# A change to a kernel

A Trainium2 kernel in raw Bass. Each change is traced through the code before it is run; then its result is given, and at the end why.

## The inputs

From the reference program:

~~~python
kernel_name = 'mk_adj_resnorm_d2_adj_512_10e2f9'
_drawn_inputs = setup_inputs
def setup_inputs(seed: int = 0):
    np.random.seed(seed)
    _w = jnp.asarray
    def _rec_inputs():
        import jax
        import jax.numpy as jnp
        _gk = jax.random.key(seed)
        x = -0.0005207 + 1.001 * jax.random.normal(jax.random.fold_in(_gk, 1), (16, 1024, 512), jnp.float32)
        _w = (1.0 + jnp.arange(1024, dtype=jnp.float32)) ** -0.5
        _w = _w / _w.mean()
        _pij = jnp.clip(0.015625 * _w[:, None] * _w[None, :], 0.0, 1.0)
        _a = jax.random.uniform(jax.random.fold_in(_gk, 2), (16, 1024, 1024)) < _pij
        _a = jnp.logical_or(_a, jnp.eye(1024, dtype=bool))
        _af = _a.astype(jnp.float32)
        adj = _af
        return x, adj
    x, adj = _rec_inputs()
    def _L0_gnn_setup():
        import jax, jax.numpy as jnp
        import numpy as np
        N = 4096
        F_IN = 512
        UNITS = 64
        HEADS = 8
        NEG_BIG = -10000000000.0
        key = jax.random.key(seed)
        ks = jax.random.split(key, 7)
        X = jax.random.normal(ks[0], (1, N, F_IN), dtype=jnp.float32)
        A = (jax.random.uniform(ks[1], (1, N, N)) < 0.008).astype(jnp.float32)
        A = jnp.maximum(A, jnp.eye(N, dtype=jnp.float32)[None])
        glorot = lambda k, shp: jax.random.uniform(k, shp, jnp.float32, -1.0, 1.0) * jnp.sqrt(6.0 / (shp[-2] + shp[-1]))
        W = glorot(ks[2], (HEADS, F_IN, UNITS))
        b = jnp.zeros((HEADS, UNITS), dtype=jnp.float32)
        a_self = glorot(ks[3], (HEADS, UNITS, 1))[..., 0]
        a_neigh = glorot(ks[4], (HEADS, UNITS, 1))[..., 0]
        return {'X': X, 'A': A, 'W': W, 'b': b, 'a_self': a_self, 'a_neigh': a_neigh}
    _L0_gnn_all = _L0_gnn_setup()
    _L0_gnn_in = {k: v for k, v in _L0_gnn_all.items() if k in ('W', 'b', 'a_self', 'a_neigh', )}
    del _L0_gnn_all
    def _L1_gnn_setup():
        import jax, jax.numpy as jnp
        import numpy as np
        EPS = 1e-06
        key = jax.random.key(seed)
        k1, k2, k3 = jax.random.split(key, 3)
        B, N, F, O = (8, 4096, 512, 512)
        x = jax.random.normal(k1, (B, N, F), dtype=jnp.float32)
        adj = jax.random.uniform(k2, (B, N, N), dtype=jnp.float32)
        W = jax.random.normal(k3, (O, 2 * F), dtype=jnp.float32) * (1.0 / np.sqrt(2 * F))
        return {'x': x, 'adj': adj, 'W': W}
    _L1_gnn_all = _L1_gnn_setup()
    _L1_gnn_in = {k: v for k, v in _L1_gnn_all.items() if k in ('W', )}
    del _L1_gnn_all
    return {
        "x": x,
        "adj": adj,
        "L0_gnn_W": _L0_gnn_in["W"],
        "L0_gnn_b": _L0_gnn_in["b"],
        "L0_gnn_a_self": _L0_gnn_in["a_self"],
        "L0_gnn_a_neigh": _L0_gnn_in["a_neigh"],
        "L1_gnn_W": _L1_gnn_in["W"],
    }
def setup_inputs(seed=0):
    import zlib
    import numpy as np
    out = dict(_drawn_inputs(seed))
    spreads = {'L0_gnn_b': (0.0, 0.1)}
    factors = {}
    for name, (base, spread) in spreads.items():
        noise = np.random.default_rng([zlib.crc32(name.encode()), seed]).standard_normal(out[name].shape)
        drawn = base * np.exp(spread * noise) if base else spread * noise
        out[name] = jnp.asarray(drawn.astype(out[name].dtype))
    for name, factor in factors.items():
        out[name] = (out[name] * factor).astype(out[name].dtype)
    return out
~~~

## The kernel

This version passes the check below. Parts that the changes do not touch are left out, as marked.

~~~python
from contextlib import ExitStack
import concourse.bass as bass
from concourse import mybir
F32 = mybir.dt.float32
F32R = mybir.dt.float32r
BF16 = mybir.dt.bfloat16
F16 = mybir.dt.float16
F8 = mybir.dt.float8e4
U16 = mybir.dt.uint16
ALU = mybir.AluOpType
ACT = mybir.ActivationFunctionType
AX = mybir.AxisListType
P = 128
LN_EPS = 1e-5
DEG_EPS = 1e-6
# ... lines 16 to 21 left out
EDGE = 0x00C0
UPPER_UNIT = 2.0 ** -9
LOWER_UNIT = -2.0
class Signal:
    def __init__(self, sem, per_batch):
        self.sem, self.per_batch = sem, per_batch
    def at(self, batch, count):
        assert 0 < count <= self.per_batch
        return batch * self.per_batch + count
def gat_sage_kernel(nc, x, adj, gat_w, gat_b, gat_self, gat_neigh, sage_w, out):
    B, N, D = x.shape
    H, _, U = gat_w.shape
    T = N // P
    KC = D // P
    HALF = T // 2
    U1 = U + 1
    HU = H * U
    SC = 2 * H
    BANK = 512
    TPB = BANK // P
    QPB = 3
    GROUPS = (T + QPB - 1) // QPB
# ... lines 44 to 54 stand in the diff
    FIRST, SECOND = slice(0, HALF), slice(HALF, T)
    CHAIN = 4 + 4 * T
    with ExitStack() as ctx:
        def sb(name, shape, dt):
            return ctx.enter_context(nc.sbuf_tensor(name, shape, dt))
# ... lines 60 to 66 stand in the diff
        w0l = sb("w0l", [P, KC, HU], F32R)
        wah_wide = sb("wah_wide", [P, (KC - 1) * SC + P], F32R)
        wal_wide = sb("wal_wide", [P, (KC - 1) * SC + P], F32R)
        wah, wal = (w[:, 0:KC * SC].rearrange("p (c n) -> p c n", c=KC) for w in (wah_wide, wal_wide))
        w1h = sb("w1h", [P, 2 * KC, D], F32R)
        w1l = sb("w1l", [P, 2 * KC, D], F32R)
        xs = sb("xs", [P, T, D], F32)
        x1_parts = sb("x1_parts", [P, 2, T, D], F16)
# ... lines 75 to 80 left out
        packed = [parts_at(0), parts_at(2 * T * D - PARTS * PART)]
        val = [[words[:, i, :, :, 0:U1] for i in range(PARTS)] for words in packed]
        val32 = sb("val32", [P, 2, 2, T, U1], F32)
        upper_halves = val32[:].rearrange("p s k t u -> p (s k t u)").bitcast(BF16).rearrange(
            "p (s k t u z) -> p s k t u z", s=2, k=2, t=T, z=2)[:, :, :, :, :, 1]
        lower = sb("lower", [P, T, U1], F32)
# ... lines 87 to 96 stand in the diff
            return words.bitcast(F8).rearrange("p (n k) -> p k n", k=2)[:, 1]
        sc_row = sb("sc_row", [SC, N], F32)
        s_bc = sb("s_bc", [P, 2, N], F32)
        x1t_h = sb("x1t_h", [P, KC, P], F32R)
        x1t_l = sb("x1t_l", [P, KC, P], F32R)
        step = sb("step", [P, STEP_SLOTS, N], U16)
        tail_x = step[:, :, :].rearrange("p s n -> p (s n)").bitcast(F32).rearrange("p (t d) -> p t d", t=HALF)
        mask = sb("mask", [P, MASK_SLOTS, N], U16)
        sc_nat = sb("sc_nat", [P, T, SC], F32)
        nmax16 = sb("nmax16", [SC, 2], F32)
        diag_first = sb("diag_first", [SC, SC], F32)
        diag16 = sb("diag16", [SC, SC], F32)
        nmax = sb("nmax", [P, SC], F32)
# ... lines 110 to 123 left out
        sd1 = sb("sd1", [P, 2], F32)
        rs1 = sb("rs1", [P, 2], F32)
        degc = sb("degc", [P, T], F32)
        warm = sb("warm", [P, 1], F32)
        deg_sum = sb("deg_sum", [P, T], F32)
        eps = sb("eps", [P, 2], F32)
# ... lines 130 to 140 stand in the diff
            "p (c n) -> p c n", c=KC)
        a_bc = z
        prod = y_out
        wa32 = sb("wa32", [P, KC, SC], F32)
        sage_raw = xs[:, :, :].rearrange("p t d -> p (t d)").rearrange("p (c f) -> p c f", c=KC)
        six = ctx.enter_context(nc.psum_tensor("six", [P, 6 * BANK], F32))
        bank = [six[:, k * BANK:(k + 1) * BANK] for k in range(6)]
        pair = ctx.enter_context(nc.psum_tensor("pair", [P, 2 * BANK], F32))
        bank += [pair[:, 0:BANK], pair[:, BANK:2 * BANK]]
        w_in = [sem(f"w_in{k}") for k in range(4)]
        pool_const, consts = sem("pool_const"), sem("consts")
        w_ready, w1_ps, w1_hi, w1_lo, wa_step = (
            sem("w_ready"), sem("w1_ps"), sem("w1_hi"), sem("w1_lo"), sem("wa_step"))
# ... lines 154 to 172 stand in the diff
        sc_f32 = signal("sc_f32", 2)
        nat_ps = signal("nat_ps", 1)
        nat_sb = signal("nat_sb", 1)
        first_max = signal("first_max", 1)
        first_diag = signal("first_diag", 1)
        diag_ok = signal("diag_ok", 1)
# ... lines 179 to 196 left out
        deg_row = signal("deg_row", T)
# ... lines 198 to 208 left out
        agg_ps = signal("agg_ps", 2 * KC)
# ... lines 210 to 218 left out
        res_ok = signal("res_ok", T)
        ln1_mv = signal("ln1_mv", T)
        ln1_sd = signal("ln1_sd", T)
        y_ok = signal("y_ok", T)
        def rows(v):
            return v.rearrange("h u -> (h u)").partition_broadcast(P)
# ... lines 225 to 231 stand in the diff
        block = ctx.enter_context(nc.Block())
        @block.sync
        def _(sp):
            for c in range(KC):
                sp.dma_start(w_raw[:, c, :].rearrange("p (h u) -> p h u", h=H),
                             gat_w[:, col(c), :].rearrange("h p u -> p h u")).then_inc(w_in[0], 16)
            for t in range(HALF):
                sp.dma_start(lead_x[:, t, :], x[0, t * P:(t + 1) * P, :]).then_inc(lead_in[t].sem, 16)
            sp.dma_start(a_bc[:, 0, :], rows(gat_self)).then_inc(w_in[1], 16)
            sp.dma_start(a_bc[:, 1, :], rows(gat_neigh)).then_inc(w_in[1], 16)
            sp.dma_start(bias_bc[:, :], rows(gat_b)).then_inc(w_in[2], 16)
            sp.dma_start(sage_raw, sage_w.rearrange("(c p) f -> p c f", p=P)).then_inc(w_in[3], 16)
            sp.sem_inc(y_stored[0], 16)
            sp.sem_inc(y_stored[1], 16)
            def load_x(b, t):
                sp.dma_start(xs[:, t, :], x[b, t * P:(t + 1) * P, :]).then_inc(x_in[t].sem, 16)
            def load_lead(b, t):
                sp.dma_start(lead_x[:, t, :], x[b, t * P:(t + 1) * P, :]).then_inc(lead_in[t].sem, 16)
# ... lines 250 to 261 stand in the diff
            def store_scores(b, i):
                sp.wait_ge(sc_f32.sem, sc_f32.at(b, i + 1))
                half = slice(i * HALF * P, (i + 1) * HALF * P)
                sp.dma_start(s_dram[:, half], sc_row[0:H, half]).then_inc(s_stored.sem, 16)
            def load_scores(b, h):
                if h >= 2:
                    sp.wait_ge(stepped.sem, stepped.at(b, (h - 1) * T))
                sp.dma_start(s_bc[:, h % 2], s_dram[h].partition_broadcast(P)).then_inc(s_in[h % 2].sem, 16)
            def first_scores(b):
                store_scores(b, 1)
# ... lines 272 to 282 stand in the diff
            for s in range(2):
# ... lines 284 to 303 stand in the diff
                        s = h - 3
                        sp.wait_ge(xt_ps.sem, xt_ps.at(b + 1, 2 * s + 2))
                        stand(sp)
                        load_adj(b + 1, s)
                sp.wait_ge(masked.sem, masked.at(b, H * T))
                stand(sp)
                for t in range(HALF, T):
# ... lines 311 to 327 stand in the diff
                load_scores(B - 1, h)
            for t in range(T):
                store_y(B - 1, t)
            for s in range(2):
                sp.wait_ge(y_stored[s], 16 * (B * T // 2 + 1))
        @block.gpsimd
        def _(pool):
            pool.memset(ident[:], 0.0).then_inc(pool_const, 1)
            pool.wait_ge(pool_const, 1)
# ... lines 337 to 343 stand in the diff
            pool.memset(wah_wide[:].bitcast(F32), 0.0).then_inc(consts, 1)
            pool.memset(wal_wide[:].bitcast(F32), 0.0).then_inc(consts, 1)
            with pool.Fori(0, B) as b:
                def norm(t):
                    if t >= 2:
                        pool.wait_ge(ln0_sum.sem, ln0_sum.at(b, t - 1))
                    pool.tensor_tensor(z[:, t % 2].rearrange("p (h u) -> p h u", h=H), feat[:, t, :, 0:U],
                                       rden[:, t, :].unsqueeze(2).broadcast_to([P, H, U]),
                                       ALU.mult).then_inc(ln0_norm.sem, 1)
# ... lines 353 to 368 left out
        def _(act):
            def copy(o, i, scale=1.0):
                return act.activation(o, i, ACT.Copy, scale=scale)
            for c in range(2 * KC):
                act.wait_ge(w1_ps, c + 1)
                copy(w1h[:, c, :], bank[c % 2][:]).then_inc(w1_hi, 1)
            def x_high(b, t):
# ... lines 376 to 392 stand in the diff
                    if g >= STEP_SLOTS:
                        act.wait_ge(masked.sem, masked.at(b, g - STEP_SLOTS + 1))
                    if jt == 0:
                        loaded = s_in[h % 2]
                        act.wait_ge(loaded.sem, loaded.at(b, 16 * (h // 2 + 1)))
                        stand(act)
                    act.activation(step[:, g % STEP_SLOTS], s_bc[:, h % 2], ACT.Sigmoid, scale=STEP,
                                   bias=n_step[:, jt, h:h + 1]).then_inc(stepped.sem, 1)
                def weight_exp(o, a, k):
                    act.wait_ge(weights_in.sem, weights_in.at(b, 3))
                    act.activation(o, a[:], ACT.Exp, scale=k).then_inc(weights.sem, 1)
                def pack_first_head(tiles):
                    act.wait_ge(val_rest.sem, val_rest.at(b, 1 if tiles.stop == HALF else 2))
                    for i in range(2):
                        copy(packed[0][:, i, :, tiles, 0:U1],
                             upper_halves[:, i, :, tiles]).then_inc(val_packed.sem, 1)
                def pack_head(h):
                    act.wait_ge(val_rest.sem, val_rest.at(b, h + 2))
                    copy(packed[h % 2][:, 0:2].rearrange("p s k t u -> p (s k t) u")[:, :, 0:U1],
# ... lines 412 to 417 left out
                pack_first_head(FIRST)
                for g in range(H * T):
# ... lines 420 to 426 left out
                    if more and g - 9 in TURN_AT:
                        if g - 9 == TURN_AT[0]:
                            act.wait_ge(ft_ps.sem, ft_ps.at(b, T))
                        x_high(b + 1, TURN_AT.index(g - 9))
                def x1_parts_of(t):
                    act.wait_ge(ln0_nb.sem, ln0_nb.at(b, t + 1))
                    act.activation(x1h[:, t, :], xs[:, t, :], ACT.Identity, bias=nb[:, t:t + 1],
                                   scale=rs[:, t:t + 1]).then_inc(x1_hi.sem, 1)
                    act.wait_ge(x1_hi.sem, x1_hi.at(b, t + 1))
                    act.activation(xs[:, t, :], xs[:, t, :], ACT.Identity, bias=nb[:, t:t + 1],
                                   scale=rs[:, t:t + 1]).then_inc(x1_ok.sem, 1)
                def x1t_high(t):
# ... lines 439 to 441 left out
                    copy(x1t_h[:], bank[5][:].rearrange("p (k n) -> p k n", k=KC)).then_inc(x1t_hi.sem, 1)
                for t in range(T):
                    act.wait_ge(ln0_mv.sem, ln0_mv.at(b, t + 1))
                    act.activation(sd[:, t:t + 1], mv[:, t, 1:2], ACT.Sqrt, bias=eps[:, 0:1],
                                   scale=1.0 / X1_SCALE ** 2).then_inc(ln0_sd.sem, 1)
                    x1_parts_of(t)
                    if more and t == 1:
# ... lines 449 to 451 left out
                def agg_high(half):
                    for f in range(KC):
                        act.wait_ge(agg_ps.sem, agg_ps.at(b, half * KC + f + 1))
                        copy(trh[:, f, :], bank[AGG_BANKS[half][f]][:]).then_inc(aggt_hi.sem, 1)
                def by_degree(t):
# ... lines 457 to 461 left out
                    copy(o2s[:, t % 2], bank[2][:], rdeg[:, t:t + 1]).then_inc(o2_sb.sem, 1)
                def ln1_root(t):
                    act.wait_ge(ln1_mv.sem, ln1_mv.at(b, t + 1))
                    act.activation(sd1[:, t % 2:t % 2 + 1], mv1[:, t % 2, 1:2], ACT.Sqrt,
                                   bias=eps[:, 1:2]).then_inc(ln1_sd.sem, 1)
                agg_high(0)
                x1t_high(1)
                for t in range(T):
                    if more and t >= HALF + 1:
# ... lines 471 to 477 stand in the diff
                    if t == HALF - 1:
                        agg_high(1)
                    if t + 2 < T:
                        x1t_high(t + 2)
                    if t >= 1:
# ... lines 483 to 491 stand in the diff
            score_rows(0, 0)
# ... lines 493 to 500 stand in the diff
        @block.vector
        def _(dve):
            dve.wait_ge(w_in[0], 16 * KC)
            dve.tensor_copy(w0h[:], w_raw).then_inc(w_ready, 1)
            dve.wait_ge(w_ready, 1)
            dve.tensor_tensor(w0l[:], w_raw, w0h[:].bitcast(F32), ALU.subtract).then_inc(w_ready, 1)
            dve.wait_ge(w_in[1], 32)
            dve.wait_ge(consts, N_CONST)
            n = 0
            for c in range(KC):
                for k in range(2):
                    dve.tensor_tensor(prod[:, 0], w_raw[:, c, :], a_bc[:, k, :], ALU.mult).then_inc(wa_step, 1)
# ... lines 513 to 521 left out
            for c in range(2 * KC):
                dve.wait_ge(w1_hi, c + 1)
                dve.tensor_tensor(w1l[:, c, :], bank[c % 2][:], w1h[:, c, :].bitcast(F32),
                                  ALU.subtract).then_inc(w1_lo, 1)
            def value_parts(b, h, tiles=slice(0, T)):
                count = 1 if tiles.stop == HALF else h + 2
                n = tiles.stop - tiles.start
                whole, rest = val32[:, 0, :, tiles], val32[:, 1, :, tiles]
# ... lines 530 to 534 left out
                dve.tensor_tensor(whole, feat[:, tiles, h, :].unsqueeze(1).broadcast_to([P, 2, n, U1]),
                                  key_w[:, :, tiles, h:h + 1].to_broadcast([P, 2, n, U1]),
                                  ALU.mult).then_inc(val_f32.sem, 1)
                dve.wait_ge(val_f32.sem, val_f32.at(b, count))
                dve.tensor_tensor(rest, whole, upper_halves[:, 0, :, tiles], ALU.subtract).then_inc(val_rest.sem, 1)
                dve.wait_ge(val_rest.sem, val_rest.at(b, count))
                dve.tensor_tensor(val[h % 2][2][:, :, tiles], rest, upper_halves[:, 1, :, tiles],
                                  ALU.subtract).then_inc(val_p2.sem, 1)
            def head_sums(b, h, k0, k1):
# ... lines 544 to 553 left out
                dve.tensor_tensor(scaled, sums[:, :, :, 1, :], factor, ALU.mult).then_inc(lower_ok.sem, k1 - k0)
                dve.wait_ge(lower_ok.sem, lower_ok.at(b, h * GROUPS + k1))
                dve.tensor_tensor(split(feat[:, q0:q1, h, :]), sums[:, :, :, 0, :], scaled,
                                  ALU.add).then_inc(head_ok.sem, k1 - k0)
            def ones_column(b):
                dve.memset(feat[:, :, :, U:U1], 1.0).then_inc(ones_ok.sem, 1)
            def x_low(b, t):
                dve.wait_ge(xt_hi.sem, xt_hi.at(b, t + 1))
# ... lines 562 to 572 stand in the diff
                                  bias_bc[:].rearrange("p (h u) -> p h u", h=H), ALU.add).then_inc(ft_sb.sem, 1)
            def first_maximum(b):
                dve.wait_ge(sc_f32.sem, sc_f32.at(b, 1))
                dve.tensor_reduce(nmax16[:, 0:1], sc_row[:, 0:HALF * P], AX.X, ALU.max).then_inc(first_max.sem, 1)
                dve.wait_ge(first_max.sem, first_max.at(b, 1))
                dve.tensor_scalar(diag_first[:], ident[0:SC, 0:SC], nmax16[:, 0:1], None,
                                  ALU.mult).then_inc(first_diag.sem, 1)
            def batch(b, more):
# ... lines 581 to 584 left out
                dve.wait_ge(sc_f32.sem, sc_f32.at(b, 2))
                dve.tensor_reduce(nmax16[:, 1:2], sc_row[:, HALF * P:N], AX.X, ALU.max).then_inc(chain.sem, tick())
                dve.wait_ge(chain.sem, chain.at(b, steps[0]))
                dve.wait_ge(first_diag.sem, first_diag.at(b, 1))
                dve.scalar_tensor_tensor(out=diag16[:], in0=ident[0:SC, 0:SC], scalar=nmax16[:, 1:2], in1=diag_first[:],
                                         op0=ALU.mult, op1=ALU.max).then_inc(diag_ok.sem, 1)
                feature_rows(b, 4)
                dve.wait_ge(nat_ps.sem, nat_ps.at(b, 1))
                dve.tensor_copy(sc_nat[:], bank[2][:, 0:T * SC].rearrange("p (t s) -> p t s", t=T)).then_inc(
# ... lines 594 to 596 left out
                dve.tensor_copy(nmax[:], bank[6][:, 0:SC]).then_inc(chain.sem, tick())
                dve.wait_ge(chain.sem, chain.at(b, steps[0]))
                n_of = nmax[:, H:SC].unsqueeze(1).broadcast_to([P, T, H])
                dve.tensor_tensor(dn[:], sc_nat[:, :, H:SC], n_of, ALU.subtract).then_inc(weights_in.sem, 1)
                dve.tensor_tensor(ts[:], sc_nat[:, :, 0:H], n_of, ALU.add).then_inc(chain.sem, tick())
                dve.tensor_scalar(n_step[:], sc_nat[:, :, H:SC], STEP, None, ALU.mult).then_inc(weights_in.sem, 1)
                dve.wait_ge(chain.sem, chain.at(b, steps[0]))
                dve.tensor_scalar(ts_hi[:], ts[:], 0.0, None, ALU.max).then_inc(weights_in.sem, 1)
                for s in range(2):
                    dve.wait_ge(y_stored[s], b * (16 * T // 2) + 16)
                dve.wait_ge(ft_sb.sem, ft_sb.at(b, HALF))
                dve.wait_ge(weights.sem, weights.at(b, 2))
# ... lines 609 to 615 stand in the diff
                    if g >= MASK_SLOTS:
                        h0, j0 = divmod(g - MASK_SLOTS, T)
                        if j0 == T - 1:
                            dve.wait_ge(sums_ps.sem, sums_ps.at(b, (h0 + 1) * GROUPS))
                        else:
                            dve.wait_ge(mask_used.sem, mask_used.at(b, h0 * (T - 1) + j0 + 1))
                    dve.tensor_tensor(mask[:, g % MASK_SLOTS], adj_t[:, jt, :], step[:, g % STEP_SLOTS],
# ... lines 623 to 634 left out
                dve.tensor_scalar(qry_w[:], qry_exp[:], UPPER_UNIT / LOWER_UNIT, None,
                                  ALU.mult).then_inc(qry_ok.sem, 1)
                for g in range(6, H * T):
                    h, jt = divmod(g, T)
                    mask_word(g)
                    if more and g - 7 in TURN_AT:
                        x_low(b + 1, TURN_AT.index(g - 7))
# ... lines 642 to 650 left out
                def last_head_rows(i, tiles):
                    dve.wait_ge(head_ok.sem, head_ok.at(b, (H - 1) * GROUPS + (1 if i == 0 else GROUPS)))
                    dve.reciprocal(rden[:, tiles, H - 1:H].unsqueeze(3),
                                   feat[:, tiles, H - 1:H, U:U1]).then_inc(rden_ok.sem, 1)
                head_sums(b, H - 1, 0, 1)
                last_head_rows(0, slice(0, QPB))
                dve.wait_ge(chain.sem, chain.at(b, steps[0]))
                dve.wait_ge(rden_ok.sem, rden_ok.at(b, 1))
                dve.tensor_tensor(z[:, 0].rearrange("p (h u) -> p h u", h=H), feat[:, 0, :, 0:U],
                                  rden[:, 0, :].unsqueeze(2).broadcast_to([P, H, U]),
                                  ALU.mult).then_inc(ln0_norm.sem, 1)
# ... lines 662 to 666 left out
                def ln0_stats(t):
# ... lines 668 to 670 left out
                    stand(dve)
                    dve.bn_aggr(mv[:, t, :], stats[:, t % 2]).then_inc(ln0_mv.sem, 1)
                def ln0_factors(t):
# ... lines 674 to 676 left out
                    dve.scalar_tensor_tensor(out=nb[:, t:t + 1], in0=mv[:, t, 0:1], scalar=-1.0, in1=rs[:, t:t + 1],
                                             op0=ALU.mult, op1=ALU.mult).then_inc(ln0_nb.sem, 1)
                def x1t_low(t):
                    dve.wait_ge(x1t_hi.sem, x1t_hi.at(b, t + 1))
                    dve.tensor_tensor(x1t_l[:], bank[5][:].rearrange("p (k n) -> p k n", k=KC),
                                      x1t_h[:].bitcast(F32), ALU.subtract).then_inc(x1t_lo.sem, 1)
                ln0_residual(0)
                for t in range(T):
                    ln0_stats(t)
                    if t + 1 < T:
                        ln0_residual(t + 1)
                    ln0_factors(t)
                    if t < 2:
# ... lines 690 to 696 stand in the diff
                    if t == 1:
                        last_head_rows(1, slice(QPB, T))
                    if more and t == 1:
                        first_maximum(b + 1)
                    if more and 2 <= t < 2 + HALF:
# ... lines 702 to 704 left out
                def ln1(t):
                    s = t % 2
                    if t >= 2:
                        dve.wait_ge(y_ok.sem, y_ok.at(b, t - 1))
                    if more and t == T - 1:
# ... lines 710 to 717 stand in the diff
                        x_low(b + 1, T - 1)
                    dve.wait_ge(o_sum.sem, o_sum.at(b, t + 1))
                    dve.scalar_tensor_tensor(out=z[:, s], in0=z[:, s], scalar=0.0, in1=xs[:, t, :],
                                             op0=ALU.max, op1=ALU.add).then_inc(res_ok.sem, 1)
                    dve.wait_ge(res_ok.sem, res_ok.at(b, t + 1))
                    dve.bn_stats(stats[:, s], z[:, s]).then_inc(chain.sem, tick())
                    dve.wait_ge(chain.sem, chain.at(b, steps[0]))
                    stand(dve)
                    dve.bn_aggr(mv1[:, s], stats[:, s]).then_inc(ln1_mv.sem, 1)
                def ln1_end(t):
# ... lines 728 to 732 left out
                    dve.tensor_scalar(y_out[:, s], z[:, s], mv1[:, s, 0:1], rs1[:, s:s + 1],
                                      ALU.subtract, ALU.mult).then_inc(y_ok.sem, 1)
                def agg_low(half):
                    for f in range(KC):
                        dve.wait_ge(aggt_hi.sem, aggt_hi.at(b, half * KC + f + 1))
                        dve.tensor_tensor(trl[:, f, :], bank[AGG_BANKS[half][f]][:], trh[:, f, :].bitcast(F32),
# ... lines 739 to 741 left out
                for t in range(T):
                    if t == HALF - 1:
                        agg_low(1)
                        x1t_low(t + 2)
                    ln1(t)
                    if t + 2 < T and t != HALF - 1:
# ... lines 748 to 756 stand in the diff
            ones_column(0)
            for t in range(HALF):
                x_low(0, t)
            for t in range(HALF):
                feature_rows(0, t)
# ... lines 762 to 769 stand in the diff
        @block.tensor
        def _(pe):
            def mm(o, l, r, start, stop):
                return pe.matmul(o, l, r, start=start, stop=stop, skip_group_check=True)
            pe.wait_ge(consts, 1)
            pe.wait_ge(w_in[3], 16)
            for f in range(2 * KC):
                if f >= 2:
                    pe.wait_ge(w1_lo, f - 1)
                for c in range(KC):
                    ins = pe.transpose(bank[f % 2][:, col(c)], sage_raw[:, c, f * P:(f + 1) * P], ident[:])
                ins.then_inc(w1_ps, 1)
            pe.wait_ge(w1_lo, 2 * KC)
            pe.wait_ge(w_ready, 4)
            pe.wait_ge(consts, N_CONST)
            def split_product(o, lh, ll, rh, rl, first=True, last=True):
                n = len(lh)
                for k in range(n):
                    for i, (a, c) in enumerate(((lh[k], rh[k]), (lh[k], rl[k]), (ll[k], rh[k]))):
                        ins = mm(o, a, c, first and k == 0 and i == 0, last and k == n - 1 and i == 2)
                return ins
            def turn_x(b, t):
                source, landed = (lead_x[:, t], lead_in[t]) if t < HALF else (tail_x[:, t - HALF], tail_in[t - HALF])
                pe.wait_ge(landed.sem, landed.at(b, 16))
                if t % HALF >= 2:
                    pe.wait_ge(xt_lo.sem, xt_lo.at(b, t - 1))
# ... lines 796 to 809 stand in the diff
                    pe.wait_ge(ft_sb.sem, ft_sb.at(b, t - 1))
                c = t % HALF
# ... lines 812 to 827 stand in the diff
                    ins = pe.transpose(bank[2][:, t * SC:(t + 1) * SC], sc_row[:, col(t)], ident[0:SC, 0:SC])
                ins.then_inc(nat_ps.sem, 1)
                pe.wait_ge(diag_ok.sem, diag_ok.at(b, 1))
                mm(bank[6][:, 0:SC], ones16[:], diag16[:], True, True).then_inc(max_ps.sem, 1)
                features(b, 5)
                def key_tile(h, jt, queries):
                    g = h * T + jt
                    pe.wait_ge(masked.sem, masked.at(b, g + 1))
                    stand(pe)
                    words = mask[:, g % MASK_SLOTS]
                    sides = (high_bytes(words), low_bytes(words))
                    for q in queries:
                        k, i = divmod(q, QPB)
                        for kind in range(2):
                            at = (2 * i + kind) * U1
                            for part in range(PARTS):
                                ins = mm(bank[3 * (h % 2) + k][:, at:at + U1],
                                         sides[kind][:, col(q)],
# ... lines 846 to 848 left out
                        if jt == T - 1 and (i == QPB - 1 or q == T - 1):
                            ins.then_inc(sums_ps.sem, 1)
                    if jt < T - 1 and q == T - 1:
                        ins.then_inc(mask_used.sem, 1)
                features(b, 6)
                features(b, 7)
                for h in range(H):
# ... lines 856 to 859 left out
                    for jt in range(T):
                        if more and h * T + jt in TURN_AT:
                            turn_x(b + 1, TURN_AT.index(h * T + jt))
                        if h == 0 and jt == HALF:
                            pe.wait_ge(val_p2.sem, val_p2.at(b, 2))
                            pe.wait_ge(val_packed.sem, val_packed.at(b, 4))
                            stand(pe)
                        if h < H - 1 or jt < T - EARLY:
                            key_tile(h, jt, range(T))
                        elif jt == T - 1:
                            for queries in (range(0, QPB), range(QPB, T)):
# ... lines 871 to 877 stand in the diff
                    features(b + 1, 2)
                    features(b + 1, 3)
                    pe.wait_ge(sc_f32.sem, sc_f32.at(b + 1, 1))
                    pe.wait_ge(ft_sb.sem, ft_sb.at(b + 1, 2))
                    stand(pe)
                def aggregate(half, f, jt, part):
                    r = (x1h, x1l)[part]
                    ins = mm(bank[AGG_BANKS[half][f]][:], r[:, jt, col(f)],
                             low_bytes(adj_t[:, jt])[:, half * HALF * P:(half + 1) * HALF * P],
                             jt == 0 and part == 0, jt == T - 1 and part == 1)
                    if jt == T - 1 and part == 1:
                        ins.then_inc(agg_ps.sem, 1)
                def turn_x1(t):
                    if t >= 1:
                        pe.wait_ge(x1t_lo.sem, x1t_lo.at(b, t))
                    for k in range(KC):
                        ins = pe.transpose(bank[5][:, col(k)], xs[:, t, col(k)], ident[:])
                    ins.then_inc(x1t_ps.sem, 1)
                def own(t):
# ... lines 897 to 899 left out
                    split_product(bank[O1_BANKS[t % 2]][:], [x1t_h[:, k, :] for k in range(KC)],
                                  [x1t_l[:, k, :] for k in range(KC)], [w1h[:, k, :] for k in range(KC)],
                                  [w1l[:, k, :] for k in range(KC)]).then_inc(o1_ps.sem, 1)
                def neighbours(t):
# ... lines 904 to 907 left out
                    at = col(t % HALF)
                    for k in range(KC):
                        if t == HALF:
                            pe.wait_ge(aggt_lo.sem, aggt_lo.at(b, KC + k + 1))
                        ins = split_product(bank[2][:], [trh[:, k, at]], [trl[:, k, at]], [w1h[:, KC + k, :]],
                                            [w1l[:, KC + k, :]], first=k == 0, last=k == KC - 1)
                    ins.then_inc(o2_ps.sem, 1)
                def aggregate_first(jt, part):
                    part_ok = (x1_hi, x1_lo)[part]
                    pe.wait_ge(part_ok.sem, part_ok.at(b, jt + 1))
                    stand(pe)
# ... lines 919 to 922 left out
                for jt in range(T):
                    aggregate_first(jt, 0)
                    aggregate_first(jt, 1)
                    if jt == 1:
                        if more:
# ... lines 928 to 934 left out
                for t in range(T):
                    if t < 2:
                        pe.wait_ge(aggt_lo.sem, aggt_lo.at(b, t + 1))
                        stand(pe)
                        for jt in range(T):
                            for part in range(2):
                                aggregate(1, 2 + t, jt, part)
                    neighbours(t)
                    if t + 1 < T:
                        own(t + 1)
# ... lines 945 to 971 stand in the diff
_INS = ["x", "adj", "L0_gnn_W", "L0_gnn_b", "L0_gnn_a_self", "L0_gnn_a_neigh", "L1_gnn_W"]
def kernel(**inputs):
    import numpy as _np
    import concourse.bacc as _bacc
    from concourse import mybir as _mybir
# ... lines 977 to 987 left out
~~~

## The check

Each version is built for the chip and then run in the instruction-level simulator with its race detector on. The run must end, and the outputs must be finite and agree with the reference within bounds. A version can fail by a data race, a semaphore race, a deadlock, NaN or inf, wrong values, a read of memory that it has not written, or a refusal by the build. The simulator fills memory that was never written with NaN and refuses most reads of bytes that still belong to an earlier tile.

## Change 1, to the kernel above

~~~diff
--- before.py
+++ after.py
@@ -44,11 +44,9 @@
     AGG_BANKS = ((0, 1, 2, 6), (7, 3, 0, 1))
     O1_BANKS = (4, 6)
     EARLY = 4
-    ADJ_BANKS = (3, 7)
-    ADJ_SLOTS = 3
-    STAGED = 6
-    DEG_ORDER = (0, 1, 2, 6, 7, 3, 4, 5)
-    DEG_AT = {0: (0,), 1: (1,), 2: (2,), 4: (6,), 5: (7,), 6: (3, 4)}
+    WORD_SLOTS = 3
+    SC_BANKS = (6, 7)
+    WORDS_AT = {0: (0,), 1: (1,), 2: (2,), 4: (3, 4), 5: (5,), 6: (6,)}
     XT_BANKS = (6, 7, 6, 7, 0, 1, 0, 1)
     FT_BANKS = (0, 1, 4, 5, 4, 5, 4, 5)
     TURN_AT = (10, 13, 18, 21)
@@ -60,7 +58,6 @@
         def sem(name):
             return ctx.enter_context(nc.semaphore(name))
         ident = sb("ident", [P, P], F32)
-        ident_bf = sb("ident_bf", [P, P], BF16)
         ones16 = sb("ones16", [SC, P], F32)
         bias_bc = sb("bias_bc", [P, HU], F32)
         w0h = sb("w0h", [P, KC, HU], F32R)
@@ -87,10 +84,10 @@
         feat = sb("feat", [P, T, H, U1], F32)
         trh = sb("trh", [P, KC, HALF * P], F32R)
         trl = sb("trl", [P, KC, HALF * P], F32R)
-        adj_nat = sb("adj_nat", [P, ADJ_SLOTS, N], F32)
+        adj_nat = sb("adj_nat", [P, 2, N], F32)
         lead_x = adj_nat[:, 0:2].rearrange("p s (k d) -> p (s k) d", k=2)
         adj_t = sb("adj_t", [P, T, N], U16)
-        row_copy = sb("row_copy", [P, N], BF16)
+        adj_word = sb("adj_word", [P, WORD_SLOTS, N], U16)
         def low_bytes(words):
             return words.bitcast(F8).rearrange("p (n k) -> p k n", k=2)[:, 0]
         def high_bytes(words):
@@ -130,11 +127,9 @@
         nb = sb("nb", [P, T], F32)
         rdeg = sb("rdeg", [P, T], F32)
         mask32 = mask[:, :, :].rearrange("p s n -> p (s n)").bitcast(F32)
-        adj_staged = mask32[:, 4 * D:8 * D].rearrange("p (s n) -> p s n", s=T - STAGED)
+        adj_staged = mask32[:, 4 * D:8 * D].rearrange("p (s n) -> p s n", s=2)
         def adj_rows_at(t):
-            return adj_nat[:, t % ADJ_SLOTS] if t < STAGED else adj_staged[:, t - STAGED]
-        def adj_halves(t):
-            return adj_rows_at(t).bitcast(BF16).rearrange("p (n z) -> p n z", z=2)[:, :, 1]
+            return (adj_nat, adj_staged)[t // 2 % 2][:, t % 2]
         o2s = mask32[:, 0:2 * D].rearrange("p (s d) -> p s d", s=2)
         y_out = mask32[:, 2 * D:4 * D].rearrange("p (s d) -> p s d", s=2)
         w_raw = feat[:, 0:4, :, :].rearrange("p a b c -> p (a b c)")[:, 0:KC * HU].rearrange(
@@ -154,19 +149,17 @@
         x_in = [Signal(sem(f"x_in{t}"), 16) for t in range(T)]
         lead_in = [Signal(sem(f"lead_in{t}"), 16) for t in range(HALF)]
         tail_in = [Signal(sem(f"tail_in{t}"), 16) for t in range(HALF)]
-        a_in = [Signal(sem(f"a_in{s}"), 16 * STAGED // ADJ_SLOTS) for s in range(ADJ_SLOTS)]
-        staged_in = [Signal(sem(f"staged_in{t}"), 16) for t in range(T - STAGED)]
-        def adj_landed(engine, b, t):
-            landed = a_in[t % ADJ_SLOTS] if t < STAGED else staged_in[t - STAGED]
-            engine.wait_ge(landed.sem, landed.at(b, 16 * (t // ADJ_SLOTS + 1) if t < STAGED else 16))
+        a_in = [Signal(sem(f"a_in{s}"), 32) for s in range(4)]
         y_stored = [sem(f"y_stored{s}") for s in range(2)]
         def signal(name, per_batch):
             return Signal(sem(name), per_batch)
         xt_ps = signal("xt_ps", T)
         xt_hi = signal("xt_hi", T)
         xt_lo = signal("xt_lo", T)
-        at_ps = signal("at_ps", T)
-        at_sb = signal("at_sb", T)
+        adj_turned = [signal(f"adj_turned{s}", 16 * len(range(s, T, WORD_SLOTS))) for s in range(WORD_SLOTS)]
+        def all_turned(engine, b):
+            for turned in adj_turned:
+                engine.wait_ge(turned.sem, turned.at(b, turned.per_batch))
         ft_ps = signal("ft_ps", T)
         ft_sb = signal("ft_sb", T)
         sc_ps = signal("sc_ps", 2)
@@ -225,7 +218,7 @@
         s_dram = nc.dram_tensor("self_scores", [H, N], F32, kind="Internal").ap()
         def col(c):
             return slice(c * P, (c + 1) * P)
-        N_CONST = 7
+        N_CONST = 6
         turnstile = sem("turnstile")
         def stand(engine):
             engine.sem_inc(turnstile, 1)
@@ -250,12 +243,14 @@
             def load_tail(b, t):
                 sp.dma_start(tail_x[:, t - HALF, :], x[b, t * P:(t + 1) * P, :]).then_inc(tail_in[t - HALF].sem, 16)
             def load_adj(b, t):
-                landed = a_in[t % ADJ_SLOTS] if t < STAGED else staged_in[t - STAGED]
-                sp.dma_start(adj_rows_at(t), adj[b, t * P:(t + 1) * P, :]).then_inc(landed.sem, 16)
-            def load_late_adj(b, t):
-                sp.wait_ge(at_ps.sem, at_ps.at(b, t - ADJ_SLOTS + 1))
-                sp.wait_ge(deg_row.sem, deg_row.at(b, DEG_ORDER.index(t - ADJ_SLOTS) + 1))
-                load_adj(b, t)
+                if t >= 4:
+                    sp.wait_ge(deg_row.sem, deg_row.at(b, t - 3))
+                sp.dma_start(adj_rows_at(t), adj[b, t * P:(t + 1) * P, :]).then_inc(a_in[t % 4].sem, 16)
+            def turn_adj(b, t):
+                sp.wait_ge(deg_row.sem, deg_row.at(b, t + 1))
+                stand(sp)
+                sp.dma_start_transpose(adj_t[:, :, col(t)],
+                                       adj_word[:, t % WORD_SLOTS, :]).then_inc(adj_turned[t % WORD_SLOTS].sem, 16)
             def store_y(b, t):
                 sp.wait_ge(y_ok.sem, y_ok.at(b, t + 1))
                 sp.dma_start(out[b, t * P:(t + 1) * P, :], y_out[:, t % 2, :]).then_inc(y_stored[t % 2], 16)
@@ -272,11 +267,10 @@
                 sp.wait_ge(s_stored.sem, s_stored.at(b, 32))
                 load_scores(b, 0)
                 load_scores(b, 1)
-            load_adj(0, 2)
             for t in range(HALF, T):
                 load_tail(0, t)
-            for t in range(STAGED, T):
-                load_adj(0, t)
+            load_adj(0, 2)
+            load_adj(0, 3)
             sp.wait_ge(w1_ps, 2 * KC)
             for t in range(T):
                 load_x(0, t)
@@ -284,20 +278,17 @@
                 sp.wait_ge(xt_ps.sem, xt_ps.at(0, 2 * s + 2))
                 load_adj(0, s)
             store_scores(0, 0)
-            for t in range(3, STAGED):
-                load_late_adj(0, t)
+            for t in range(T):
+                turn_adj(0, t)
+                if t + 4 < T:
+                    load_adj(0, t + 4)
             with sp.Fori(0, B - 1) as b:
                 first_scores(b)
                 for s in range(2):
-                    sp.wait_ge(at_ps.sem, at_ps.at(b, STAGED - 2 + s))
-                    stand(sp)
-                    sp.wait_ge(deg_row.sem, deg_row.at(b, T - 1 + s))
+                    sp.wait_ge(deg_row.sem, deg_row.at(b, 5 + s))
                     stand(sp)
                     load_lead(b + 1, 2 * s)
                     load_lead(b + 1, 2 * s + 1)
-                sp.wait_ge(at_ps.sem, at_ps.at(b, STAGED))
-                stand(sp)
-                load_adj(b + 1, 2)
                 for h in range(2, H):
                     load_scores(b, h)
                     if h in (3, 4):
@@ -311,17 +302,22 @@
                     load_tail(b + 1, t)
                 sp.wait_ge(sums_ps.sem, sums_ps.at(b, H * GROUPS))
                 stand(sp)
-                for t in range(STAGED, T):
+                for t in (2, 3):
                     load_adj(b + 1, t)
                 store_scores(b + 1, 0)
                 for t in range(T):
-                    for late in {4: (3, 4), 5: (5,)}.get(t, ()):
-                        load_late_adj(b + 1, late)
+                    if t == 1:
+                        sp.wait_ge(agg_ps.sem, agg_ps.at(b, 2 * KC))
+                    for turned in {1: (0, 1), 2: (2,), 5: (3, 4), 6: (5,), 7: (6,)}.get(t, ()):
+                        turn_adj(b + 1, turned)
+                    for late in {0: (4,), 1: (5,), 2: (6,), 5: (7,)}.get(t, ()):
+                        load_adj(b + 1, late)
                     sp.wait_ge(res_ok.sem, res_ok.at(b, t + 1))
                     load_x(b + 1, t)
                     if t >= 2:
                         store_y(b, t - 2)
                 store_y(b, T - 2)
+                turn_adj(b + 1, T - 1)
                 store_y(b, T - 1)
             first_scores(B - 1)
             for h in range(2, H):
@@ -337,7 +333,6 @@
             pool.affine_select(out=ident[:], in_=ident[:], compare_op=ALU.not_equal, fill=1.0, base=0,
                                pattern=[[-1, P]], channel_multiplier=1).then_inc(consts, 1)
             pool.wait_ge(consts, 1)
-            pool.tensor_copy(ident_bf[:], ident[:]).then_inc(consts, 1)
             pool.memset(ones16[:], 1.0).then_inc(consts, 1)
             pool.memset(eps[:, 0:1], LN_EPS / X1_SCALE ** 2).then_inc(consts, 1)
             pool.memset(eps[:, 1:2], LN_EPS * X1_SCALE ** 2).then_inc(consts, 1)
@@ -376,17 +371,18 @@
                 act.wait_ge(xt_ps.sem, xt_ps.at(b, t + 1))
                 copy(trh[:, :, col(t % HALF)],
                      bank[XT_BANKS[t]][:].rearrange("p (k n) -> p k n", k=KC)).then_inc(xt_hi.sem, 1)
-            def degrees(b, t):
-                done = DEG_ORDER.index(t)
-                adj_landed(act, b, t)
-                if done:
-                    act.wait_ge(deg_row.sem, deg_row.at(b, done))
-                act.activation(row_copy[:], adj_rows_at(t), ACT.Copy,
+            def adj_words(b, t):
+                landed = a_in[t % 4]
+                act.wait_ge(landed.sem, landed.at(b, 16 * (t // 4 + 1)))
+                if t >= WORD_SLOTS:
+                    turned = adj_turned[t % WORD_SLOTS]
+                    act.wait_ge(turned.sem, turned.at(b, 16 * (t // WORD_SLOTS)))
+                act.activation(adj_word[:, t % WORD_SLOTS], adj_rows_at(t), ACT.Copy, scale=float(EDGE),
                                accum_out=deg_sum[:, t:t + 1]).then_inc(deg_row.sem, 1)
             def score_rows(b, i):
                 act.wait_ge(sc_ps.sem, sc_ps.at(b, i + 1))
                 half = slice(i * HALF * P, (i + 1) * HALF * P)
-                copy(sc_row[:, half], bank[6][0:SC, :]).then_inc(sc_f32.sem, 1)
+                copy(sc_row[:, half], bank[SC_BANKS[i]][0:SC, :]).then_inc(sc_f32.sem, 1)
             def batch(b, more):
                 def make_step(g):
                     h, jt = divmod(g, T)
@@ -471,7 +467,7 @@
                         act.wait_ge(o2_ps.sem, o2_ps.at(b, t))
                         x_high(b + 1, t - 1)
                     if more and t == T - 1:
-                        degrees(b + 1, 5)
+                        adj_words(b + 1, 7)
                         act.wait_ge(o2_ps.sem, o2_ps.at(b, T))
                         x_high(b + 1, T - 1)
                     by_degree(t)
@@ -483,9 +479,9 @@
                         ln1_root(t - 1)
                     if more and t == 0:
                         act.wait_ge(rdeg_ok.sem, rdeg_ok.at(b, 1))
-                        act.wait_ge(deg_row.sem, deg_row.at(b, T))
-                    for row in DEG_AT.get(t, ()) if more else ():
-                        degrees(b + 1, row)
+                        all_turned(act, b)
+                    for row in WORDS_AT.get(t, ()) if more else ():
+                        adj_words(b + 1, row)
                 ln1_root(T - 1)
             for t in range(HALF):
                 x_high(0, t)
@@ -493,8 +489,8 @@
             act.wait_ge(ft_ps.sem, ft_ps.at(0, HALF))
             for t in range(HALF, T):
                 x_high(0, t)
-            for t in DEG_ORDER:
-                degrees(0, t)
+            for t in range(T):
+                adj_words(0, t)
             with act.Fori(0, B - 1) as b:
                 batch(b, True)
             batch(B - 1, False)
@@ -562,11 +558,6 @@
                 c = t % HALF
                 dve.tensor_tensor(trl[:, :, col(c)], bank[XT_BANKS[t]][:].rearrange("p (k n) -> p k n", k=KC),
                                   trh[:, :, col(c)].bitcast(F32), ALU.subtract).then_inc(xt_lo.sem, 1)
-            def adj_rows(b, t):
-                dve.wait_ge(at_ps.sem, at_ps.at(b, t + 1))
-                dve.tensor_scalar(adj_t[:, :, col(t)],
-                                  bank[ADJ_BANKS[t % 2]][:].bitcast(BF16).rearrange("p (k n) -> p k n", k=T),
-                                  float(EDGE), None, ALU.mult).then_inc(at_sb.sem, 1)
             def feature_rows(b, t):
                 dve.wait_ge(ft_ps.sem, ft_ps.at(b, t + 1))
                 dve.tensor_tensor(feat[:, t, :, 0:U], bank[FT_BANKS[t]][:].rearrange("p (h u) -> p h u", h=H),
@@ -609,7 +600,7 @@
                 dve.wait_ge(ones_ok.sem, ones_ok.at(b, 1))
                 value_parts(b, 0, FIRST)
                 feature_rows(b, 5)
-                dve.wait_ge(at_sb.sem, at_sb.at(b, T))
+                all_turned(dve, b)
                 def mask_word(g):
                     h, jt = divmod(g, T)
                     dve.wait_ge(stepped.sem, stepped.at(b, g + 1))
@@ -690,7 +681,7 @@
                         head_sums(b, H - 1, 1 + t, 2 + t)
                     if t == 0:
                         dve.wait_ge(deg_row.sem, deg_row.at(b, T))
-                        dve.tensor_scalar(degc[:], deg_sum[:], DEG_EPS, LOWER_UNIT, ALU.max,
+                        dve.tensor_scalar(degc[:], deg_sum[:], EDGE * DEG_EPS, LOWER_UNIT / EDGE, ALU.max,
                                           ALU.mult).then_inc(deg_max.sem, 1)
                         dve.wait_ge(deg_max.sem, deg_max.at(b, 1))
                         dve.reciprocal(rdeg[:], degc[:]).then_inc(rdeg_ok.sem, 1)
@@ -710,8 +701,6 @@
                         ones_column(b + 1)
                     if more and t >= HALF + 1:
                         x_low(b + 1, t - 1)
-                        adj_rows(b + 1, 2 * (t - HALF - 1))
-                        adj_rows(b + 1, 2 * (t - HALF - 1) + 1)
                     dve.wait_ge(o2_sb.sem, o2_sb.at(b, t + 1))
                     dve.tensor_tensor(z[:, s], bank[O1_BANKS[s]][:], o2s[:, s], ALU.add).then_inc(o_sum.sem, 1)
                     if more and t == T - 1:
@@ -748,9 +737,6 @@
                         x1t_low(t + 2)
                     if t >= 1:
                         ln1_end(t - 1)
-                if more:
-                    adj_rows(b + 1, 6)
-                    adj_rows(b + 1, 7)
                 ln1_end(T - 1)
                 assert steps[0] == chain.per_batch, steps
             dve.wait_ge(w_in[2], 16)
@@ -762,8 +748,6 @@
             first_maximum(0)
             for t in range(HALF, T):
                 x_low(0, t)
-            for t in range(T):
-                adj_rows(0, t)
             with dve.Fori(0, B - 1) as b:
                 batch(b, True)
             batch(B - 1, False)
@@ -796,14 +780,6 @@
                 for k in range(KC):
                     ins = pe.transpose(bank[XT_BANKS[t]][:, col(k)], source[:, col(k)], ident[:])
                 ins.then_inc(xt_ps.sem, 1)
-            def turn_adj(b, t):
-                adj_landed(pe, b, t)
-                if t >= 2:
-                    pe.wait_ge(at_sb.sem, at_sb.at(b, t - 1))
-                for jt in range(T):
-                    ins = pe.transpose(bank[ADJ_BANKS[t % 2]][:].bitcast(BF16)[:, col(jt)],
-                                       adj_halves(t)[:, col(jt)], ident_bf[:])
-                ins.then_inc(at_ps.sem, 1)
             def features(b, t):
                 pe.wait_ge(xt_lo.sem, xt_lo.at(b, t + 1))
                 if t >= 4:
@@ -812,16 +788,20 @@
                 split_product(bank[FT_BANKS[t]][:], [trh[:, k, col(c)] for k in range(KC)],
                               [trl[:, k, col(c)] for k in range(KC)], [w0h[:, k, :] for k in range(KC)],
                               [w0l[:, k, :] for k in range(KC)]).then_inc(ft_ps.sem, 1)
-            def scores(b, i):
-                pe.wait_ge(xt_lo.sem, xt_lo.at(b, (i + 1) * HALF))
-                split_product(bank[6][:], [wah_wide[:, k * SC:k * SC + P] for k in range(KC)],
-                              [wal_wide[:, k * SC:k * SC + P] for k in range(KC)],
-                              [trh[:, k, :] for k in range(KC)],
-                              [trl[:, k, :] for k in range(KC)]).then_inc(sc_ps.sem, 1)
+            def scores(b, i, tiles):
+                pe.wait_ge(xt_lo.sem, xt_lo.at(b, i * HALF + tiles.stop))
+                at = slice(tiles.start * P, tiles.stop * P)
+                ins = split_product(bank[SC_BANKS[i]][:, at], [wah_wide[:, k * SC:k * SC + P] for k in range(KC)],
+                                    [wal_wide[:, k * SC:k * SC + P] for k in range(KC)],
+                                    [trh[:, k, at] for k in range(KC)],
+                                    [trl[:, k, at] for k in range(KC)])
+                if tiles.stop == HALF:
+                    ins.then_inc(sc_ps.sem, 1)
+            def second_half(b):
+                scores(b, 1, slice(0, HALF - 1))
+                scores(b, 1, slice(HALF - 1, HALF))
+                features(b, 4)
             def batch(b, more):
-                pe.wait_ge(sc_f32.sem, sc_f32.at(b, 1))
-                scores(b, 1)
-                features(b, 4)
                 pe.wait_ge(sc_f32.sem, sc_f32.at(b, 2))
                 stand(pe)
                 for t in range(T):
@@ -871,7 +851,7 @@
                                 for late_jt in range(T - EARLY, T):
                                     key_tile(h, late_jt, queries)
                 if more:
-                    scores(b + 1, 0)
+                    scores(b + 1, 0, FIRST)
                     features(b + 1, 0)
                     features(b + 1, 1)
                     pe.wait_ge(head_ok.sem, head_ok.at(b, H * GROUPS))
@@ -945,27 +925,22 @@
                     if t + 2 < T:
                         turn_x1(t + 2)
                     if more and HALF <= t < T - 1:
-                        turn_adj(b + 1, 2 * (t - HALF))
-                        turn_adj(b + 1, 2 * (t - HALF) + 1)
-                    if more and HALF <= t < T - 1:
                         turn_x(b + 1, t)
                     if more and t == T - 2:
                         turn_x(b + 1, T - 1)
                 if more:
-                    turn_adj(b + 1, 6)
-                    turn_adj(b + 1, 7)
+                    second_half(b + 1)
                     pe.wait_ge(o2_sb.sem, o2_sb.at(b, T))
                     pe.wait_ge(o_sum.sem, o_sum.at(b, T))
             for t in range(HALF):
                 turn_x(0, t)
-            scores(0, 0)
+            scores(0, 0, FIRST)
             for t in range(HALF):
                 features(0, t)
             pe.wait_ge(ft_sb.sem, ft_sb.at(0, 2))
             for t in range(HALF, T):
                 turn_x(0, t)
-            for t in range(T):
-                turn_adj(0, t)
+            second_half(0)
             with pe.Fori(0, B - 1) as b:
                 batch(b, True)
             batch(B - 1, False)
~~~

### Trace

1. Hunks in order.
- Constants: `ADJ_BANKS`, `STAGED`, `DEG_ORDER` go; `WORD_SLOTS = 3`, `SC_BANKS = (6, 7)`, `WORDS_AT` come.
- `ident_bf` goes; `adj_nat` shrinks from 3 slots to 2; `row_copy` becomes `adj_word` [P,3,N] U16; `adj_rows_at` has a new mapping.
- Semaphores: `a_in` is now 4 of 32 per batch; `staged_in`, `at_ps`, `at_sb` go; three `adj_turned` come. `N_CONST` 7→6.
- SP: `load_adj`, new `turn_adj` (DMA transpose into `adj_t`), new prologue and tail schedules.
- Pool: one copy removed. ACT: `degrees` becomes `adj_words`; score rows read bank 6 or 7.
- DVE: `adj_rows` goes; `all_turned`; degree scaling.
- PE: `turn_adj` goes; `scores` takes tiles; `second_half(b+1)` moves into the tail of batch b.

2. Space and constants. Per partition: `adj_nat` −4096 B, `row_copy` −2048, `ident_bf` −256, `adj_word` +6144: net −256. Semaphores: 7 removed (3 `a_in`, 2 `staged_in`, `at_ps`, `at_sb`), 7 added. The `consts` increments are affine_select 1, ones16 1, eps 2, wah and wal 2: six, so the wait for `N_CONST` is met.

3. Values. ACT writes Copy(192·a) to U16, giving 0 or 0x00C0, the same word the removed multiply made. By the Trainium skill on activation tables, the accumulator adds the fp32 results, so `deg_sum` is 192·degree, at most 196608, exact. `degc` = max(192d, 192eps)·(−2/192) = −2·max(d, eps) to rounding. Closed.

4. Is the transpose legal, and does it give the old layout? The source is `adj_word[:, slot, :]`, 128×1024 of 2 bytes, in SBUF; the destination is `adj_t[:, :, col(t)]`, [128,8,128], with 256-byte column offsets. The Trainium skill on DMA engines asks for HWDGE, an SBUF destination, 2-byte elements, partitions a multiple of 16 and 32-byte alignment; all hold on SP. Needed is adj_t[p,jt,128t+q] = word[q,128jt+p], the old PE layout. The natural reading of a 1024-row result over a [128,8,128] destination gives that, but the builder's handling of the 3-D form is not printed; some risk remains. Only SP issues transposes among the printed lines, so the warned two-stream corruption has no second stream.

5. Row slots. `(adj_nat, adj_staged)[t // 2 % 2][:, t % 2]`: rows 0,1 in nat; 2,3 in staged; 4,5 nat; 6,7 staged. Row t reuses row t−4's slot, and `load_adj` waits `deg_row.at(b, t - 3)`, which is that row's ACT read. ACT order in the tail is 0;1;2;3,4;5;6;7 (`WORDS_AT` plus row 7 in t=7), so the counts mean rows. `lead_x(b+1)` tiles 2s, 2s+1 overlay nat slot s, last read by row 4+s: `deg_row.at(b,5+s)` covers it. Rows 0,1 of b+1 enter nat only after `xt_ps.at(b + 1, 2 * s + 2)`.

6. Does the staged region collide with masks? It is mask words 4D:8D. Rows 2,3 of b+1 load after `sums_ps.at(b, H * GROUPS)`, when all mask reads are done. Rows 6,7 load at SP t=2 and t=5 of the tail. The next batch's masks follow DVE `all_turned`, which follows the transposes, which follow the ACT reads through `deg_row`. `y_out` and `o2s` use 0:4D. Closed.

7. `adj_word` slots. For t=3,4,5 ACT waits 16 on slots 0,1,2; for t=6,7 it waits 32 on slots 0,1. Per-batch totals are 48, 48, 32. Row 0 of the next batch is preceded by `all_turned(act, b)` at ACT t=0. Can two transposes in flight share a semaphore, so that a wait is met by mixed completions? Turn 3 needs `deg_row` 4, which needs `adj_turned[0]` ≥ 16, full landing of turn 0; the same holds for 4, 5, 6 and 7, and across batches through `all_turned`. No. For `a_in`, load t+4 follows ACT's wait for load t, and load(b+1,t) follows `deg_row` of row t+4 of b. Closed.

8. WAR on `adj_t`. Its batch-b readers are the DVE masks and the PE aggregates. SP passes `masked.at(b, H*T)` earlier, and `agg_ps.at(b, 8)` at t=1 before turns 0 and 1. The half-1 aggregates f=2,3 run at PE t=0,1, so count 8 is the last read. RAW: DVE waits all three totals before `mask_word`; PE gets it through `masked`. Closed.

9. Deadlock in the tail. SP t=0: load 4 needs ACT row 0, which of the turns needs only batch b's. SP t=1: agg_ps 8, then turns 0,1 (ACT t=1), load 5. SP t=2: turn 2 (ACT t=2), load 6. SP t=5: turns 3,4 need ACT t=4, which needs turns 0,1 and load 4; load 7 follows. SP t=6: turn 5 needs ACT t=5, with turn 2 and load 5 done. SP t=7: turn 6 needs ACT t=6, which needs turn 3, issued at SP t=5.
ACT t=7 row 7 needs load 7 and turn 4, both SP t=5, whose preceding wait is res_ok 5; DVE reaches that with ACT t=4's `by_degree`. `x_high(b+1,7)` then lets `x_low(7)` and res_ok 8 go. `store_y(t-2)` still comes in SP step t, so a y_out slot is freed before the ln1_end two tiles later. `turn_adj(b+1,7)` needs deg_row 8, already reachable. No cycle.
The prologue alternates turn t and load t+4 against ACT rows 0..7: row 3 needs turn 0, row 4 needs load 4, each issued earlier on SP. No cycle.

10. PSUM in the moved `second_half(b+1)`. It now stands before the waits for o2_sb T and o_sum T. Scores write bank 7, last holding `AGG_BANKS[1][0]`, evacuated by `aggt_lo` KC+1, on which PE waits in `neighbours(HALF)`. Suspicion: `features(b+1,4)` writes bank 4, which is `O1_BANKS[0]`, read by DVE at ln1(6). PE's preceding `scores` waits `xt_lo.at(b+1, 8)`. `x_low(b+1, T-1)` is issued in ln1(7), and DVE already passed `wait_ge(o_sum.sem, o_sum.at(b, 7))` in ln1(6). So the bank-4 read had finished. o1 of tile 7 is in bank 6 and o2 in bank 2, untouched until the following waits. `ft_sb` 3 also frees feature 2 from bank 4. Closed.

11. Is the split score group sound? Columns 0:384 run a whole group, then 384:512 start with first_mm. By the Trainium skill on PSUM, that clears bits of the bank, not data, and the first group is already complete. Reads of `trh`: the first piece waits xt_lo 7 (tiles 4,5,6), the second xt_lo 8. `x_high(7)` writes column block 3 only, disjoint from the first piece. `sc_ps` increments only where `tiles.stop == HALF`, so twice per batch, matching its `per_batch` of 2.

12. The removed `wait_ge(sc_f32.at(b,1))` protected bank 6. The next bank-6 write after scores 0 follows sc_f32 1 in the tail, or sc_f32 2 in batch 0. The ACT call of `score_rows(b, 1)` is in lines left out; its bank follows `SC_BANKS[1]` by index. In the prologue, bank 7 held XT tile 3, whose x_low precedes xt_lo 7.

13. Weighing. The riskiest accesses are the bank-4 write in `features(b+1,4)`, closed by the xt_lo 8 wait behind o_sum 7, and the overwrite of `adj_t`, closed by the agg_ps 8 wait on SP. What stays open is acceptance and index order of the 3-D SBUF-to-SBUF transpose. No fault follows from the printed lines; the forecast is a pass.

Verdict before the run: it passes the check (chance of passing: 77 in 100).

### Result

The version passed the check. It also gave the right result on a Trainium2 chip.

## Why change 1 passed

A near version failed with a semaphore race:

~~~text
SemaphoreRace: Activation (I-545) waits for semaphore $136 adj_turned >= 16, which can be met by SP (I-88) (incremented it to 16) and also by SP (I-92) (incremented it to 32): on hardware the wait may pass after either.
~~~

From that version to this one:

~~~diff
--- before.py
+++ after.py
@@ -157,5 +157,8 @@
         xt_hi = signal("xt_hi", T)
         xt_lo = signal("xt_lo", T)
-        adj_turned = signal("adj_turned", 16 * T)
+        adj_turned = [signal(f"adj_turned{s}", 16 * len(range(s, T, WORD_SLOTS))) for s in range(WORD_SLOTS)]
+        def all_turned(engine, b):
+            for turned in adj_turned:
+                engine.wait_ge(turned.sem, turned.at(b, turned.per_batch))
         ft_ps = signal("ft_ps", T)
         ft_sb = signal("ft_sb", T)
@@ -246,5 +249,7 @@
             def turn_adj(b, t):
                 sp.wait_ge(deg_row.sem, deg_row.at(b, t + 1))
-                sp.dma_start_transpose(adj_t[:, :, col(t)], adj_word[:, t % WORD_SLOTS, :]).then_inc(adj_turned.sem, 16)
+                stand(sp)
+                sp.dma_start_transpose(adj_t[:, :, col(t)],
+                                       adj_word[:, t % WORD_SLOTS, :]).then_inc(adj_turned[t % WORD_SLOTS].sem, 16)
             def store_y(b, t):
                 sp.wait_ge(y_ok.sem, y_ok.at(b, t + 1))
@@ -371,5 +376,6 @@
                 act.wait_ge(landed.sem, landed.at(b, 16 * (t // 4 + 1)))
                 if t >= WORD_SLOTS:
-                    act.wait_ge(adj_turned.sem, adj_turned.at(b, 16 * (t - WORD_SLOTS + 1)))
+                    turned = adj_turned[t % WORD_SLOTS]
+                    act.wait_ge(turned.sem, turned.at(b, 16 * (t // WORD_SLOTS)))
                 act.activation(adj_word[:, t % WORD_SLOTS], adj_rows_at(t), ACT.Copy, scale=float(EDGE),
                                accum_out=deg_sum[:, t:t + 1]).then_inc(deg_row.sem, 1)
@@ -474,5 +480,5 @@
                     if more and t == 0:
                         act.wait_ge(rdeg_ok.sem, rdeg_ok.at(b, 1))
-                        act.wait_ge(adj_turned.sem, adj_turned.at(b, 16 * T))
+                        all_turned(act, b)
                     for row in WORDS_AT.get(t, ()) if more else ():
                         adj_words(b + 1, row)
@@ -595,5 +601,5 @@
                 value_parts(b, 0, FIRST)
                 feature_rows(b, 5)
-                dve.wait_ge(adj_turned.sem, adj_turned.at(b, 16 * T))
+                all_turned(dve, b)
                 def mask_word(g):
                     h, jt = divmod(g, T)
~~~

The riskiest point is the reuse of an `adj_word` slot while several DMA transposes are in flight. Rows 0, 1 and 2 take no turn wait, so SP may have transposes 0, 1 and 2 outstanding when ACT comes to row 3, which overwrites slot 0.

The near version had one counter. ACT's row 3 waited for `16 * (t - WORD_SLOTS + 1)` = 16. The message says that this level can be met by I-88 (to 16) and also by I-92 (to 32); these are likely the transposes of rows 0 and 1, with I-545 as row 3's wait.

The deciding rule is in the Trainium skill on DMA engines, and the message agrees. Each engine used increments on its own and an HWDGE issuer writes the remainder at once, so two DMAs in flight on one semaphore can mix their counts to 16. It asks for one semaphore per in-flight slot.

The passing code has `adj_turned[t % WORD_SLOTS]` and waits `16 * (t // WORD_SLOTS)`. Transpose 3 shares slot 0's semaphore, but `deg_row.at(b, t + 1)` holds it until ACT has written row 3, after the wait for 16. So each semaphore has one transpose outstanding, and `all_turned` on ACT keeps that true across batches. The change's transposes also gave the right result on the chip.

The trace in hindsight. Step 7 decided it: it asked whether two transposes can share a semaphore and closed that with the chain from `deg_row` 4 to `adj_turned[0]` ≥ 16. That is the near version's fault. Recounted: waits 16, 16, 16, 32, 32 and totals 48, 48, 32. Step 13 ranked the bank-4 write and the `adj_t` overwrite as riskiest, while the near run's fault was in the counters of step 7. Step 4 left the three-dimensional transpose destination open as builder behaviour not printed; the pass settles acceptance and index order, and the chip run confirms the result. Step 12 noted that the call `score_rows(b, 1)` is left out.

To carry over. When engine work is replaced by DMA transposes that may be outstanding together, check for each partial wait that every DMA on that semaphore which it does not count is ordered after the wait, or after the completion of the DMAs that it counts; a semaphore per buffer slot, with reuse gated by that wait, meets this.
